# A change to a kernel

A Trainium2 kernel in Tile. Each change is traced through the code before it is run; then its result is given, and at the end why.

## The inputs

From the reference program:

~~~python
kernel_name = 'mk_gnn_preln_d1_gnn_r8_49c34e'
_drawn_inputs = setup_inputs
def setup_inputs(seed: int=0):
    np.random.seed(seed)
    _w = jnp.asarray
    def _rec_inputs():
        import jax
        import jax.numpy as jnp
        _gk = jax.random.key(seed)
        x = -0.000202 + 1 * jax.random.normal(jax.random.fold_in(_gk, 1), (12500, 128), jnp.float32)
        _s = jax.random.randint(jax.random.fold_in(_gk, 2), (200000,), 0, 12500, jnp.int32)
        _d = jax.random.randint(jax.random.fold_in(_gk, 3), (200000,), 0, 12500, jnp.int32)
        _loop = jnp.arange(12500, dtype=jnp.int32)
        src = jnp.concatenate([_s, _d, _loop])
        dst = jnp.concatenate([_d, _s, _loop])
        _o = jnp.argsort(dst, stable=True)
        src = src[_o]
        dst = dst[_o]
        edge_attr_64 = 0.000155561 + 1.00019 * jax.random.normal(jax.random.fold_in(_gk, 11), (412500, 64), jnp.float32)
        return (x, src, dst, edge_attr_64)
    x, src, dst, edge_attr_64 = _rec_inputs()
    def _L0_gnn_setup():
        import jax, jax.numpy as jnp
        import numpy as np
        N_NODES, N_EDGES = (6250, 75000)
        NODE_DIM, EDGE_DIM = (128, 64)
        H, HD = (4, 32)
        key = jax.random.key(seed)
        k = jax.random.split(key, 6)
        node_features = jax.random.normal(k[0], (N_NODES, NODE_DIM), jnp.float32)
        edge_indices = jax.random.randint(k[1], (2, N_EDGES), 0, N_NODES, jnp.int32)
        edge_features = jax.random.normal(k[2], (N_EDGES, EDGE_DIM), jnp.float32)
        W_node = jax.random.normal(k[3], (H * HD, NODE_DIM), jnp.float32) / np.sqrt(NODE_DIM).astype(np.float32)
        W_edge = jax.random.normal(k[4], (H * HD, EDGE_DIM), jnp.float32) / np.sqrt(EDGE_DIM).astype(np.float32)
        a = jax.random.normal(k[5], (H, 3 * HD), jnp.float32)
        return {'node_features': node_features, 'edge_indices': edge_indices, 'edge_features': edge_features, 'W_node': W_node, 'W_edge': W_edge, 'a': a}
    _L0_gnn_all = _L0_gnn_setup()
    _L0_gnn_in = {k: v for k, v in _L0_gnn_all.items() if k in ('W_node', 'W_edge', 'a')}
    del _L0_gnn_all
    return {'x': x, 'src': src, 'dst': dst, 'edge_attr_64': edge_attr_64, 'L0_gnn_W_node': _L0_gnn_in['W_node'], 'L0_gnn_W_edge': _L0_gnn_in['W_edge'], 'L0_gnn_a': _L0_gnn_in['a']}
def setup_inputs(seed=0):
    import zlib
    import numpy as np
    out = dict(_drawn_inputs(seed))
    spreads = {}
    factors = {}
    for name, (base, spread) in spreads.items():
        noise = np.random.default_rng([zlib.crc32(name.encode()), seed]).standard_normal(out[name].shape)
        drawn = base * np.exp(spread * noise) if base else spread * noise
        out[name] = jnp.asarray(drawn.astype(out[name].dtype))
    for name, factor in factors.items():
        out[name] = (out[name] * factor).astype(out[name].dtype)
    return out
~~~

## The kernel

This version passes the check below. Parts that the changes do not touch are left out, as marked.

~~~python
from contextlib import ExitStack
import concourse.bass as bass
import concourse.tile as tile
from concourse import mybir
from concourse.bass import ds
from concourse.masks import make_identity
from concourse._compat import with_exitstack
F32 = mybir.dt.float32
BF16 = mybir.dt.bfloat16
I32 = mybir.dt.int32
AF = mybir.ActivationFunctionType
OP = mybir.AluOpType
AX = mybir.AxisListType
ENG = mybir.EngineType
P = 128
N = 12500
D = 128
E = 412500
K = 64
H = 4
HD = D // H
T = 7
CE = T * P
CT = 2 * T
NCH = -(-E // CE)
LAST = -(-(E - (NCH - 1) * CE) // P)
SB = 4
CB = 2 * SB
NBT = -(-NCH // CB)
NSC = NBT * SB
NC2 = NSC * 2
COLS = NSC * CT
HALF = 4 * P
MB = 2
MC = MB * CB
W = 32
G = 3
NB = -(-N // P)
NQ = NB * (P // W)
GB = 7
XB = 9
XS = 3
R = CB * H
NQT = P // R
AW = HD + 3
HB = HD + 1
EROW = H * AW
ROW = EROW + H
BUF = max(CE, MC * 2 * AW, CB * H * AW)
BANKS = 2
BIG = 2.0**100
EPS = 1e-5
def tiles_of(sc):
    return [T if c < NCH - 1 else LAST for c in (2 * sc, 2 * sc + 1) if c < NCH]
def merges():
    pairs = [(b, b + MB - 1) for b in range(0, NBT - MB, MB)]
    return pairs + [(b, b) for b in range(len(pairs) * MB, NBT)]
def merge_of(b):
    return next((i, j) for i, j in merges() if i <= b <= j)
def chunks_of(first, last):
    return min((last + 1) * CB, NCH) - first * CB
def parts():
    got, b0 = [], 0
    for n in [GB] * 13 + [5, NB - 13 * GB - 5]:
        last = (b0 + n) * P + 2 * W
        b = next((b for _, b in merges() if (b + 1) * CB * CE * N >= last * E), NBT - 1)
        got.append((b0, n, b if b0 + n < NB else NBT - 1))
        b0 += n
    return got
def groups_of(n):
    if n <= 4:
        return [(0, n, 0)]
    return [(0, 4, 0), (n - 4, 4, n - 4)]
@with_exitstack
def kernel_body(
    ctx: ExitStack,
    tc: tile.TileContext,
    x: bass.AP,
    src: bass.AP,
    dst: bass.AP,
    dstc: bass.AP,
    ef: bass.AP,
    w_node: bass.AP,
    w_edge: bass.AP,
    a_col: bass.AP,
    out: bass.AP,
):
    nc = tc.nc
    NG = -(-NC2 // P)
    const = ctx.enter_context(tc.tile_pool(name="const", bufs=1))
    dram = ctx.enter_context(tc.tile_pool(name="dram", bufs=1, space=bass.MemoryType.DRAM))
    table = dram.tile([NB * P, ROW], F32, name="table")
    pens = dram.tile([NC2, CE + 1], F32, name="pens")
    ident = const.tile([P, P], F32, name="ident")
    make_identity(nc, ident)
    rsame = const.tile([P, W], F32, name="rsame")
    tsel = const.tile([P, P // W], F32, name="tsel")
    riota = const.tile([P, W], F32, name="riota")
    nc.gpsimd.iota(riota, pattern=[[1, W]], base=0, channel_multiplier=0,
                   allow_small_or_imprecise_dtypes=True)
    eps = const.tile([P, 1], F32, name="eps")
    nc.gpsimd.memset(eps, EPS)
    rcol = const.tile([P, 1], F32, name="rcol")
    floor = const.tile([P, NC2], F32, name="floor")
    acc = const.tile([P, NQ, AW], F32, name="acc")
    lastm = const.tile([P, NC2, 2], F32, name="lastm")
    new = const.tile([P, NC2], F32, name="new")
    nid = const.tile([P, NC2 // 4], F32, name="nid")
    q0 = const.tile([1, NC2], I32, name="q0")
    least_i = const.tile([1, NC2], I32, name="least_i")
    wa3 = const.tile([P, SB, R], F32, name="wa3")
    ext = const.tile([P, NG, 2], F32, name="ext")
    base = const.tile([1, NC2], F32, name="base")
    bad = const.tile([1, NC2], F32, name="bad")
    left_row = const.tile([1, NSC], F32, name="left_row")
    down = const.tile([1, NSC], F32, name="down")
    nc.gpsimd.iota(down, pattern=[[-1, NSC]], base=NSC, channel_multiplier=0,
                   allow_small_or_imprecise_dtypes=True)
    total = const.tile([1, 1], I32, name="total")
    twb = const.tile([P, 2, 2, R], F32, name="twb")
    nc.gpsimd.memset(twb, 0.0)
    gate = const.tile([P, 1], F32, name="gate")
    sums = const.tile([W, 1], F32, name="sums")
    carry_m = const.tile([P, 1], F32, name="carry_m")
    nc.gpsimd.memset(carry_m, 0.0)
    carry = const.tile([P, AW - 1], F32, name="carry")
    nc.gpsimd.memset(carry, 0.0)
    indices = ctx.enter_context(tc.tile_pool(name="indices", bufs=3))
    def index(b):
        got = []
        for what, name in ((src, "src"), (dst, "dst")):
            t = indices.tile([P, SB * CT], I32, name=name)
            nc.sync.dma_start(t, what[:, b * SB * CT:(b + 1) * SB * CT])
            got.append(t)
        return got
    with (
        tc.manual_schedule(),
        tc.tile_pool(name="prep1", bufs=1) as p1,
        tc.tile_pool(name="prep2", bufs=2) as p2,
        tc.tile_pool(name="prep_ps", bufs=2, space=bass.MemoryType.PSUM) as pps,
    ):
        wn = p1.tile([P, D], F32, name="wn")
        nc.scalar.dma_start(wn, w_node)
        we = p1.tile([P, 2, K], F32, name="we")
        for s in range(2):
            nc.scalar.dma_start(we[:, s, :], w_edge)
        ac = p1.tile([P, 3], F32, name="ac")
        nc.scalar.dma_start(ac, a_col)
        first = p1.tile([P, 1], F32, name="first")
        nc.scalar.activation(first, eps, AF.Sqrt)
        pid = p1.tile([P, 1], I32, name="pid")
        nc.gpsimd.iota(pid, pattern=[[0, 1]], base=0, channel_multiplier=1)
        pr = p1.tile([P, 2], I32, name="pr")
        nc.vector.tensor_scalar(pr[:, 0:1], pid, W - 1, None, op0=OP.bitwise_and)
        nc.vector.tensor_scalar(pr[:, 1:2], pid, 5, None, op0=OP.arith_shift_right)
        prf = p1.tile([P, 2], F32, name="prf")
        nc.vector.tensor_copy(prf, pr)
        nc.vector.tensor_copy(rcol, prf[:, 0:1])
        nc.vector.tensor_scalar(tsel, riota[:, 0:P // W], prf[:, 1:2], None, op0=OP.is_equal)
        nc.vector.tensor_scalar(rsame, riota, rcol, None, op0=OP.is_equal)
        nc.gpsimd.memset(ext, 0.0)
        nc.gpsimd.memset(wa3, 0.0)
        wall = p1.tile([P, ROW], F32, name="wall")
        nc.gpsimd.memset(wall, 0.0)
        rises, pens_sb = [], []
        def load_extents():
            for g in range(NG):
                n = min(P, NC2 - g * P)
                dch = p1.tile([P, CE], I32, name=f"dch{g}")
                nc.sync.dma_start(dch[:n, :], dstc[g * P:g * P + n, :])
                rise = p1.tile([P, CE - 1], I32, name=f"rise{g}")
                pen = p1.tile([P, CE + 1], F32, name=f"pen{g}")
                nc.gpsimd.memset(pen, -BIG)
                rises.append((dch, rise))
                pens_sb.append(pen)
        def extent(g):
            n = min(P, NC2 - g * P)
            (dch, rise), pen = rises[g], pens_sb[g]
            nc.vector.tensor_tensor(rise[:n, :], dch[:n, 1:], dch[:n, :CE - 1], op=OP.subtract)
            nc.vector.tensor_scalar(pen[:n, 1:CE], rise[:n, :], 0.0, -BIG, op0=OP.not_equal, op1=OP.mult)
            nc.sync.dma_start(pens[g * P:g * P + n, :], pen[:n, :])
            nc.vector.tensor_reduce(ext[:n, g, 0:1], dch[:n, :], AX.X, OP.min)
            nc.vector.tensor_reduce(ext[:n, g, 1:2], rise[:n, :], AX.X, OP.min)
        class Rows:
            pass
        sizes = [XS, 2 * XS] + [XB] * ((NB - 3 * XS) // XB)
        sizes += [2 * XS, NB - sum(sizes) - 2 * XS]
        def load_rows(b0, n):
            full = min(n, (N - b0 * P) // P)
            s = Rows()
            s.b0, s.n = b0, n
            s.x = p2.tile([P, XB, D], F32, name="xg", bufs=5)
            nc.sync.dma_start(s.x[:, :full, :],
                              x[b0 * P:(b0 + full) * P, :].rearrange("(b p) d -> p b d", p=P))
            if full < n:
                nc.gpsimd.memset(s.x[:, full, :], 0.0)
                rest = N - (b0 + full) * P
                nc.sync.dma_start(s.x[:rest, full, :], x[(b0 + full) * P:N, :])
            s.stats = p2.tile([P, XB, 2, 3], F32, name="stats", bufs=5)
            s.units = []
            for i0 in range(0, n, XS):
                u = Rows()
                u.s, u.i0, u.m = s, i0, min(XS, n - i0)
                s.units.append(u)
            return s
        def measure(u):
            s = u.s
            for i in range(u.i0, u.i0 + u.m):
                nc.vector.bn_stats(s.stats[:, i, :, :].rearrange("p a b -> p (a b)"), s.x[:, i, :])
            if u is not s.units[-1]:
                return
            n = s.n
            tot = p2.tile([P, XB, 2], F32, name="tot", bufs=5)
            nc.vector.tensor_tensor(tot[:, :n, :], s.stats[:, :n, 0, 1:], s.stats[:, :n, 1, 1:], op=OP.add)
            dif = p2.tile([P, XB], F32, name="dif", bufs=5)
            nc.vector.tensor_tensor(dif[:, :n], s.stats[:, :n, 0, 1], s.stats[:, :n, 1, 1], op=OP.subtract)
            nc.vector.scalar_tensor_tensor(dif[:, :n], dif[:, :n], D / 4.0, dif[:, :n], op0=OP.mult, op1=OP.mult)
            nc.vector.tensor_tensor(dif[:, :n], dif[:, :n], tot[:, :n, 1], op=OP.add)
            s.mean2, s.var = tot[:, :n, 0], dif[:, :n]
            measured.append(s)
        def root(s):
            n = s.n
            s.rstd = p2.tile([P, XB], F32, name="rstd", bufs=5)
            nc.scalar.activation(s.rstd[:, :n], s.var, AF.Sqrt, bias=eps, scale=1.0 / D)
            rooted.append(s)
        def deviate(s):
            n = s.n
            nc.vector.reciprocal(s.rstd[:, :n], s.rstd[:, :n])
            s.shift = p2.tile([P, XB], F32, name="shift", bufs=5)
            nc.vector.scalar_tensor_tensor(s.shift[:, :n], s.mean2, -0.5, s.rstd[:, :n], op0=OP.mult, op1=OP.mult)
        def normalize(u):
            s = u.s
            u.hn = p2.tile([P, XS, D], F32, name="hn", bufs=3)
            for i in range(u.m):
                k = slice(u.i0 + i, u.i0 + i + 1)
                if i == XS - 1 and u.i0 < 2 * XS:
                    nc.vector.tensor_scalar(u.hn[:, i, :], s.x[:, k, :].rearrange("p b d -> p (b d)"),
                                            s.rstd[:, k], s.shift[:, k], op0=OP.mult, op1=OP.add)
                else:
                    nc.scalar.activation(u.hn[:, i, :], s.x[:, k, :].rearrange("p b d -> p (b d)"), AF.Identity,
                                         scale=s.rstd[:, k], bias=s.shift[:, k])
        def turn(u):
            pt = pps.tile([P, XS, P], F32, name="pt")
            for i in range(u.m):
                nc.tensor.transpose(pt[:, i, :], u.hn[:, i, :], ident)
            u.pt = pt
        def keep_turned(u):
            u.hT = p2.tile([P, XS, P], F32, name="hT", bufs=3)
            nc.vector.tensor_scalar(u.hT[:, :u.m, :], u.pt[:, :u.m, :], 0.0, None, op0=OP.max)
        def project(u):
            u.ph = pps.tile([P, XS, ROW], F32, name="ph")
            for i in range(u.m):
                nc.tensor.matmul(u.ph[:, i, :], u.hT[:, i, :], wall, start=True, stop=True)
        def keep_rows(u):
            s = u.s
            if u is s.units[0]:
                s.rows = p2.tile([P, XB, ROW], F32, name="rows")
            rows = s.rows[:, u.i0:u.i0 + u.m, :]
            nc.scalar.copy(rows, u.ph[:, :u.m, :])
            nc.gpsimd.memset(rows[:, :, :EROW].rearrange("p b (h k) -> p b h k", h=H)[:, :, :, HD:HD + 2], 1.0)
            return s if u is s.units[-1] else None
        def write(s):
            nc.scalar.dma_start(table[s.b0 * P:(s.b0 + s.n) * P, :].rearrange("(b p) c -> p b c", p=P),
                                s.rows[:, :s.n, :])
        starts = [sum(sizes[:i]) for i in range(len(sizes))]
        groups, units, measured, rooted = [], [], [], []
        def load_next():
            if len(groups) < len(sizes):
                s = load_rows(starts[len(groups)], sizes[len(groups)])
                groups.append(s)
                units.extend(s.units)
        for _ in range(5):
            load_next()
        ahead = 8
        for u in units[:ahead - 2]:
            measure(u)
            for s in rooted:
                deviate(s)
            rooted.clear()
            for s in measured:
                root(s)
            measured.clear()
        a_diag = p1.tile([P, 3, H], F32, name="a_diag")
        nc.vector.tensor_tensor(a_diag, ac[:, :, None].to_broadcast([P, 3, H]),
                                tsel[:, None, :].to_broadcast([P, 3, H]), op=OP.mult)
        pw = pps.tile([P, D], F32, name="pw", bufs=1)
        nc.tensor.transpose(pw, wn, ident)
        wall_h = wall[:, :EROW].rearrange("p (h k) -> p h k", h=H)
        nc.vector.tensor_copy(wall_h[:, :, :HD], pw.rearrange("p (h d) -> p h d", h=H))
        pa = pps.tile([P, 2 * H], F32, name="pw", bufs=1)
        nc.tensor.matmul(pa, wn, a_diag[:, 0:2, :].rearrange("p j h -> p (j h)"), start=True, stop=True)
        nc.vector.tensor_copy(wall_h[:, :, AW - 1], pa[:, :H])
        nc.vector.tensor_copy(wall[:, EROW:], pa[:, H:])
        full = None
        k = -2
        while k < len(units):
            for s in rooted:
                deviate(s)
            rooted.clear()
            if 0 <= k:
                project(units[k])
            if k + 2 < len(units):
                normalize(units[k + 2])
            for s in measured:
                root(s)
            measured.clear()
            if full:
                write(full)
            if k + 2 < len(units):
                turn(units[k + 2])
                u = units[k + 2]
                if u is u.s.units[-1]:
                    load_next()
            full = keep_rows(units[k]) if 0 <= k else None
            if k + ahead < len(units):
                measure(units[k + ahead])
            if k + 2 < len(units):
                keep_turned(units[k + 2])
            if k == 4:
                early = [index(b) for b in range(2)]
                load_extents()
            k += 1
        write(full)
        nc.scalar.copy(acc.rearrange("p q d -> p (q d)"), carry_m.to_broadcast([P, NQ * AW]))
        pe = pps.tile([P, H], F32, name="pw", bufs=1)
        nc.tensor.matmul(pe, we.rearrange("p s k -> p (s k)"), a_diag[:, 2, :], start=True, stop=True)
        for s in range(2):
            for j in range(SB):
                at = (2 * j + s) * H
                nc.vector.tensor_copy(wa3[s * K:(s + 1) * K, j, at:at + H], pe[s * K:(s + 1) * K, :])
        for g in range(NG):
            extent(g)
        pb = [pps.tile([P, NC2], F32, name=f"pb{k}", bufs=1) for k in range(2)]
        for k in range(2):
            for g in range(NG):
                n = min(P, NC2 - g * P)
                nc.tensor.matmul(pb[k][:, g * P:g * P + n], ext[:n, g, k:k + 1].to_broadcast([n, P]),
                                 ident[:n, :n], start=True, stop=True)
        low = p1.tile([P, NC2], F32, name="low")
        nc.vector.tensor_copy(low, pb[0])
        top = p1.tile([P, NC2], F32, name="top")
        nc.vector.tensor_tensor_scan(top, low, low, 0.0, op0=OP.max, op1=OP.max)
        off = p1.tile([P, NC2], F32, name="off")
        nc.vector.tensor_tensor(off, low, top, op=OP.is_lt)
        nc.vector.scalar_tensor_tensor(off, pb[1], 0.0, off, op0=OP.is_lt, op1=OP.max)
        nc.vector.tensor_copy(bad, off[0:1, :])
        nc.vector.scalar_tensor_tensor(base, bad, -float(W), low[0:1, :], op0=OP.mult, op1=OP.add)
        nc.vector.scalar_tensor_tensor(floor, off, -1e6, low, op0=OP.mult, op1=OP.add)
        bi = p1.tile([P, NC2], I32, name="bi")
        nc.vector.tensor_copy(bi, top)
        nc.vector.tensor_copy(least_i, bi[0:1, :])
        bl = p1.tile([P, NC2], I32, name="bl")
        nc.vector.tensor_scalar(bl, bi, 5, None, op0=OP.arith_shift_right)
        nc.vector.tensor_copy(q0, bl[0:1, :])
        qn = p1.tile([P, NC2], F32, name="qn")
        nc.vector.tensor_copy(qn, bl)
        bm = p1.tile([P, NC2], F32, name="bm")
        nc.vector.tensor_scalar(bl, bi, W - 1, None, op0=OP.bitwise_and)
        nc.vector.tensor_copy(bm, bl)
        later = p1.tile([P, NC2], F32, name="later")
        nc.vector.tensor_scalar(later, bm, rcol, None, op0=OP.is_gt)
        nc.vector.tensor_tensor(qn, qn, later, op=OP.add)
        nc.vector.memset(new[:, 0:1], -BIG)
        nc.vector.tensor_tensor(new[:, 1:], qn[:, 1:], qn[:, :NC2 - 1], op=OP.not_equal)
        last = p1.tile([P, NC2], F32, name="last")
        nc.vector.memset(last, 1.0)
        nc.vector.tensor_copy(last[:, :NCH - 1], new[:, 1:NCH])
        nc.vector.tensor_scalar(new[:, 1:], new[:, 1:], -BIG, None, op0=OP.mult)
        nc.vector.tensor_tensor(lastm[:, :, 1], last, later, op=OP.mult)
        nc.vector.tensor_tensor(lastm[:, :, 0], last, lastm[:, :, 1], op=OP.subtract)
        for a in range(4):
            r = slice(a * W, (a + 1) * W)
            nc.vector.tensor_scalar(nid[r, :], top[r, :].rearrange("p (b a) -> p b a", a=4)[:, :, a], rcol[r, :],
                                    None, op0=OP.add)
    stack = ctx.enter_context(ExitStack())
    work = stack.enter_context(tc.tile_pool(name="work", bufs=1))
    even = stack.enter_context(tc.tile_pool(name="even", bufs=1))
    ps = stack.enter_context(tc.tile_pool(name="ps", bufs=1, space=bass.MemoryType.PSUM))
    bank = ps.tile([P, T * R + W + GB * 4 + NC2 // 4], F32, name="exr")
    ex_ps = bank[:, :T * R].rearrange("p (t r) -> p t r", t=T)
    rows_ps = bank[:, T * R:T * R + W]
    em_ps = bank[:, T * R + W:T * R + W + GB * 4]
    nid_ps = bank[:, T * R + W + GB * 4:]
    nc.scalar.copy(rows_ps, riota)
    nc.scalar.copy(nid_ps, nid)
    hot = work.tile([P, T, CB, W], F32, name="hot")
    class Batch:
        pass
    def load(s):
        c0 = s.b * CB
        s.eft = work.tile([P, SB, CE], F32, name="eft")
        nc.sync.dma_start(s.eft, ef[s.b * SB:(s.b + 1) * SB, :, :].rearrange("j p e -> p j e"))
        s.mem = work.tile([P, 2, CE], F32, name="mem")
        for k in range(2):
            rows = dstc[c0 + 4 * k:c0 + 4 * k + 4, :]
            nc.sync.dma_start(s.mem[:, k, :].bitcast(I32), rows[:, None, :].to_broadcast([4, W, CE]))
        _, at = nc.values_load_multi_w_load_instructions(
            least_i[0:1, c0:c0 + CB], engines=[ENG.SP], min_val=0, max_val=NB * P - W,
            skip_runtime_bounds_check_because="a dst is at most N, and N + W at most NB * P")
        for i, v in enumerate(at):
            r = (i % 4) * W
            nc.sync.dma_start(twb[r:r + W, s.b % 2, i // 4, i * H:(i + 1) * H], table[ds(v, W), EROW:])
        s.hs = (work if s.b % 2 else even).tile([P, SB * CT, ROW], F32, name="hs")
        s.tiles = []
        for t in range(T):
            for sc in range(s.b * SB, (s.b + 1) * SB):
                held = tiles_of(sc) + [0, 0]
                for c in range(2):
                    i = (sc - s.b * SB) * CT + c * T + t
                    if t < held[c]:
                        s.tiles.append(i)
                    else:
                        nc.vector.memset(s.hs[:, i, :], 0.0)
    def gather(s, sums=None):
        if sums is not None:
            nc.gpsimd.tensor_copy(gate[:W, :], sums)
        for i in s.tiles:
            nc.gpsimd.indirect_dma_start(
                out=s.hs[:, i, :], out_offset=None, in_=table[:, :],
                in_offset=bass.IndirectOffsetOnAxis(ap=s.src[:, i:i + 1], axis=0))
    def load_pen(s):
        s.pen = work.tile([R, CE + 1], F32, name="pen")
        rows = pens[s.b * CB:(s.b + 1) * CB, :]
        nc.sync.dma_start(s.pen, rows[:, None, :].to_broadcast([CB, H, CE + 1]))
    def begin(s):
        for k in range(2):
            pair = 2 * s.b + k
            nc.vector.tensor_tensor(s.mem[:, k, :], s.mem[:, k, :].bitcast(I32),
                                    nid_ps[:, pair:pair + 1].to_broadcast([P, CE]), op=OP.is_equal)
        s.z = ps.tile([R, CE], F32, name="z")
        for part in (slice(0, HALF), slice(HALF, CE)):
            for j in range(SB):
                nc.tensor.matmul(s.z[:, part], wa3[:, j, :], s.eft[:, j, part], start=(j == 0), stop=False)
        for part in (slice(0, HALF), slice(HALF, CE)):
            for k in range(2):
                nc.tensor.matmul(s.z[:, part], twb[:, s.b % 2, k, :], s.mem[:, k, part], start=False,
                                 stop=(k == 1))
        dk = work.tile([P, SB * CT], I32, name="dk")
        nc.vector.tensor_scalar(dk, s.dst, W - 1, None, op0=OP.bitwise_and)
        key = work.tile([P, SB * CT], F32, name="key")
        nc.vector.tensor_tensor(key.rearrange("p (c t) -> p c t", t=T), s.dst.rearrange("p (c t) -> p c t", t=T),
                                floor[:, s.b * CB:(s.b + 1) * CB, None].to_broadcast([P, CB, T]), op=OP.subtract)
        nc.vector.tensor_scalar(key, key, float(W), float(W), op0=OP.is_ge, op1=OP.mult)
        nc.vector.tensor_tensor(key, key, dk, op=OP.add)
        for q0 in range(0, s.chunks, 2):
            k = key[:, q0 * T:q0 * T + CT].rearrange("p (q t) -> p q t", t=T)
            nc.vector.tensor_tensor(hot[:, :, q0:q0 + 2, :].rearrange("p t q r -> p q t r"),
                                    rows_ps[:, None, None, :].to_broadcast([P, 2, T, W]),
                                    k[:, :, :, None].to_broadcast([P, 2, T, W]), op=OP.is_equal)
    def weigh(s):
        zst = work.tile([P, T, R], F32, name="zst")
        nc.vector.transpose(zst.rearrange("p t i -> p (t i)"),
                            s.hs[:, :, :EROW].rearrange("p (q t) (h k) -> p t q h k", t=T, h=H)[:, :, :, :, AW - 1])
        att = work.tile([P, BUF], F32, name="a")[:R, :CE]
        def grouped(what, g):
            return what.rearrange("r (t g i) -> r g t i", g=NQT, i=R)[:, g, :, :]
        for g in range(NQT):
            nc.vector.tensor_tensor(grouped(s.z, g), grouped(s.z, g), zst[g * R:(g + 1) * R, :, :], op=OP.add)
            nc.scalar.activation(grouped(att, g), grouped(s.z, g), AF.Identity, scale=0.2)
        nc.vector.tensor_tensor(s.z, s.z, att, op=OP.max)
        up = ps.tile([P, BANKS * 512], F32, name="up")[:R, :CE]
        nc.vector.tensor_tensor_scan(up, s.pen[:, :CE], s.z, 0.0, op0=OP.add, op1=OP.max)
        m = work.tile([P, BUF], F32, name="m")[:R, :CE]
        nc.vector.tensor_tensor_scan(m[:, ::-1], s.pen[:, CE:0:-1], up[:, ::-1], 0.0, op0=OP.add, op1=OP.max)
        nc.vector.tensor_tensor(att, s.z, m, op=OP.subtract)
        both = work.tile([P, 2, T, R], F32, name="both")
        for g in range(NQT):
            nc.scalar.activation(both[g * R:(g + 1) * R, 0, :, :], grouped(att, g), AF.Exp)
        for g in range(NQT):
            nc.vector.scalar_tensor_tensor(both[g * R:(g + 1) * R, 1, :, :], grouped(s.pen[:, 1:], g), -1.0 / BIG,
                                           grouped(m, g), op0=OP.mult, op1=OP.mult)
        nc.vector.transpose(ex_ps.rearrange("p t r -> p (t r)"), both[:, 0, :, :].rearrange("p t r -> p (t r)"))
        nc.vector.transpose(s.hs[:, :, :EROW].rearrange("p (q t) (h k) -> p t q h k", t=T, h=H)[:, :, :, :, AW - 1],
                            both[:, 1, :, :].rearrange("p t r -> p (t r)"))
    def scatter(s):
# ... lines 476 to 478 left out
        for q0 in range(0, s.chunks, step):
            w = min(step, s.chunks - q0)
            for q in range(q0, q0 + w):
                n = held[q]
                rows = by_chunk[:, q, :n, :].rearrange("p t (h k) -> p t h k", h=H)[:, :, :, :HB]
                nc.vector.tensor_tensor(
                    rows, rows, ex_ps[:, :n, q * H:(q + 1) * H, None].to_broadcast([P, n, H, HB]), op=OP.mult)
            pa = ps.tile([P, G * H * AW], F32, name="pa", bufs=2)
            n = held[q0 + w - 1]
# ... lines 488 to 494 left out
    def collect(s, q0, w, pa):
        first, last = merge_of(s.b)
        if s.b + 2 < NBT and q0 + w == s.chunks:
            nc.scalar.copy(sums, pa[:W, 0:1])
        if s.b == first and q0 == 0:
            n = chunks_of(first, last)
            r = work.tile([P, AW * (MC + 1)], F32, name="r")
            merged["r"] = r[:, :AW * (n + 1)].rearrange("p (d c) -> p d c", d=AW)
        for q in range(w):
            at = 1 + (s.b - first) * CB + q0 + q
            for h in range(H):
# ... lines 506 to 509 left out
                else:
                    nc.scalar.copy(to, pa[q * W:(q + 1) * W, k:k + AW])
    def merge(c0, n):
        r = merged["r"]
        flat = (AW - 1) * (n + 1)
        f = ps.tile([P, BANKS * 512], F32, name="up")[:, :flat].rearrange("p (d c) -> p d c", d=AW - 1)
        nc.vector.memset(f[:, :, 0], 0.0)
        m = r[:, AW - 1, 1:n + 1]
        run = work.tile([P, MC + 1], F32, name="run")
        nc.vector.tensor_copy(run[:, 0:1], carry_m)
        mc = work.tile([P, MC], F32, name="mc")
# ... lines 521 to 524 left out
        dif = work.tile([P, 2, MC], F32, name="dif")
        nc.vector.tensor_tensor(dif[:, 0, :n], run[:, 0:n], run[:, 1:n + 1], op=OP.subtract)
        nc.vector.tensor_tensor(dif[:, 0, :n], dif[:, 0, :n], new[:, c0:c0 + n], op=OP.add)
        nc.vector.tensor_tensor(dif[:, 1, :n], m, run[:, 1:n + 1], op=OP.subtract)
        nc.scalar.activation(f[:, :HD + 1, 1:n + 1], dif[:, 0, None, :n].to_broadcast([P, HD + 1, n]), AF.Exp)
        scale = work.tile([P, MC], F32, name="scale")
# ... lines 531 to 535 left out
        val = work.tile([P, CE], F32, name="up")[:, :flat].rearrange("p (d c) -> p d c", d=AW - 1)
# ... lines 537 to 540 left out
        put = work.tile([P, BUF], F32, name="a")[:, :MC * 2 * AW].rearrange("p (c j d) -> p c j d", c=MC, j=2)
        here = ps.tile([P, MC, 2], F32, name="here")[:, :n, :]
# ... lines 543 to 548 left out
        for i0 in range(0, n, CB):
            k = min(CB, n - i0)
            _, got = nc.values_load_multi_w_load_instructions(
                q0[0:1, c0 + i0:c0 + i0 + k], engines=[ENG.DVE], min_val=0, max_val=NQ - 2,
                skip_runtime_bounds_check_because="a dst is at most N, so its column is at most N // W")
            for i, v in enumerate(got):
                cols = acc[:, ds(v, 2), :]
                nc.vector.tensor_tensor(cols, cols, put[:, i0 + i, :, :], op=OP.add)
    def count_windows():
        nc.vector.memset(ext[:, :, 1], 0.0)
        for g in range(NG):
            n = min(P, NC2 - g * P)
            dch = work.tile([P, CE], I32, name="up")
            nc.sync.dma_start(dch[:n, :], dstc[g * P:g * P + n, :])
            nc.vector.tensor_reduce(ext[:n, g, 1:2], dch[:n, :], AX.X, OP.max)
        far = work.tile([P, NG], I32, name="far")
        nc.vector.tensor_tensor(far, ext[:, :, 1], ext[:, :, 0], op=OP.subtract)
        nc.vector.tensor_scalar(far, far, 5, None, op0=OP.arith_shift_right)
        more = work.tile([P, NG], F32, name="more")
        nc.vector.tensor_copy(more, far)
        row = ps.tile([1, NC2], F32, name="here")
        for g in range(NG):
            n = min(P, NC2 - g * P)
            nc.tensor.matmul(row[:, g * P:g * P + n], more[:n, g:g + 1], ident[:n, :n], start=True, stop=True)
        both = work.tile([1, NC2], F32, name="both")
# ... lines 574 to 576 left out
        sum_f = work.tile([1, 1], F32, name="sum_f")
        nc.vector.tensor_reduce(sum_f, left_row, AX.X, OP.add)
        need = work.tile([P, CE], F32, name="up")[0:1, :NC2]
# ... lines 580 to 585 left out
        more_f = work.tile([1, 1], F32, name="more_f")
        nc.vector.tensor_reduce(more_f, both, AX.X, OP.add)
        nc.vector.tensor_scalar(more_f, more_f, 1.0, None, op0=OP.min)
        nc.vector.tensor_tensor(total, more_f, sum_f, op=OP.max)
    def finish(pool, psum, tag, em, b0, n, by_act=False):
        q = slice(b0 * 4, (b0 + n) * 4)
        full = min(n, (N - b0 * P) // P)
        left = N - (b0 + full) * P
        xg = pool.tile([P, GB, D], F32, name="xg")
# ... lines 595 to 600 left out
        rest = pool.tile([P, GB * 4], F32, name="rest")[:, :n * 4]
# ... lines 602 to 605 left out
        wgt = pool.tile([P, BUF], F32, name="a")[:, :GB * 4 * HD].rearrange("p (q d) -> p q d", d=HD)
# ... lines 607 to 609 left out
        po = psum.tile([P, 2, 512], F32, name=tag)[:, :, :2 * GB * HD].rearrange("p k (h b d) -> p k h b d", h=2, d=HD)
        for h in range(H):
            for s in range(4):
                if by_act:
                    nc.scalar.copy(po[s * W:(s + 1) * W, h // 2, h % 2, :n, :], w4[h * W:(h + 1) * W, :n, s, :])
                    continue
                nc.tensor.matmul(po[s * W:(s + 1) * W, h // 2, h % 2, :n, :],
# ... lines 617 to 621 left out
        def store():
            nc.sync.dma_start(out[b0 * P:(b0 + full) * P, :].rearrange("(b p) d -> p b d", p=P), xg[:, :full, :])
            if full < n:
                nc.sync.dma_start(out[(b0 + full) * P:N, :], xg[:left, full, :])
        return store
    batches = {}
    def batch(b):
        if b not in batches:
            s = batches[b] = Batch()
            s.b = b
            s.chunks = min(CB, NCH - b * CB)
        return batches[b]
    stores = []
    with tc.manual_schedule():
        for b in range(-1, NBT):
            if b == -1:
                for k in range(2):
                    batch(k).src, batch(k).dst = early[k]
                load_pen(batch(0))
            elif b + 2 < NBT:
                batch(b + 2).src, batch(b + 2).dst = index(b + 2)
            if b + 1 < NBT:
                load(batch(b + 1))
# ... lines 645 to 663 left out
            for b0, n, behind in parts():
                if behind == b:
                    stores.append(finish(work, ps, "up", em_ps, b0, n, b + 2 < NBT))
        for store in stores:
            store()
    stack.close()
    stack = ctx.enter_context(ExitStack())
    work = stack.enter_context(tc.tile_pool(name="rest", bufs=1))
    ps = stack.enter_context(tc.tile_pool(name="rest_ps", bufs=1, space=bass.MemoryType.PSUM))
    def window():
        neg_big = work.tile([P, 1], F32, name="neg_big")
        nc.vector.memset(neg_big, -BIG)
        ones = work.tile([1, P], F32, name="ones")
        nc.vector.memset(ones, 1.0)
        rsum = work.tile([P, P // W, W], F32, name="rsum")
        nc.vector.tensor_copy(rsum, rsame[:, None, :].to_broadcast([P, P // W, W]))
        tn = work.tile([P, NB, H], F32, name="tn")
        nc.sync.dma_start(tn, table[:, EROW:].rearrange("(b p) h -> p b h", p=P))
        tq = work.tile([P, NQ], F32, name="tq")
        for s in range(P // W):
            ptn = ps.tile([P, NB], F32, name="pz")
# ... lines 685 to 689 left out
        hit = work.tile([1, NSC], F32, name="hit")
        nc.vector.scalar_tensor_tensor(hit, left_row, 0.0, down, op0=OP.is_gt, op1=OP.mult)
        first = work.tile([1, 1], F32, name="first")
        nc.vector.tensor_reduce(first, hit, AX.X, OP.max)
        sel = work.tile([1, NSC], F32, name="sel")
        nc.vector.tensor_scalar(sel, down, first, None, op0=OP.is_equal)
        got = work.tile([1, 3], F32, name="got")
        rows = [base.rearrange("p (s c) -> p s c", c=2)[:, :, c] for c in range(2)]
        for i, row in enumerate([left_row] + rows):
            nc.vector.tensor_tensor(hit, sel, row, op=OP.mult)
            nc.vector.tensor_reduce(got[:, i:i + 1], hit, AX.X, OP.add)
        nc.vector.tensor_tensor(left_row, left_row, sel, op=OP.subtract)
        start = work.tile([1, 2], F32, name="start")
        nc.vector.scalar_tensor_tensor(start, got[:, 0:1].to_broadcast([1, 2]), float(W), got[:, 1:3],
                                       op0=OP.mult, op1=OP.add)
        none = work.tile([1, 1], F32, name="none")
        nc.vector.tensor_scalar(none, first, 0.0, 1e6, op0=OP.is_equal, op1=OP.mult)
        nc.vector.tensor_scalar(start, start, none, None, op0=OP.add)
        vals = work.tile([1, 3], I32, name="vals")
        nc.vector.tensor_scalar(first, first, -1.0, float(NSC), op0=OP.mult, op1=OP.add)
        nc.vector.tensor_scalar(vals[:, 0:1], first, float(NSC - 1), None, op0=OP.min)
        low = work.tile([1, 2], F32, name="low")
        nc.vector.tensor_scalar(low, start, float(W * (NQ - 2)), 0.0, op0=OP.min, op1=OP.max)
        nc.vector.tensor_copy(vals[:, 1:3], low)
        nc.vector.tensor_scalar(vals[:, 1:3], vals[:, 1:3], 5, None, op0=OP.arith_shift_right)
# ... lines 715 to 717 left out
        eft = work.tile([P, CE], F32, name="eft")
        nc.sync.dma_start(eft, ef[ds(sc, 1), :, :].rearrange("o p e -> p (o e)"))
        src_w = work.tile([P, CT], I32, name="src_w")
        nc.sync.dma_start(src_w, src.rearrange("p (s t) -> p s t", t=CT)[:, ds(sc, 1), :])
        dw = work.tile([P, CT], I32, name="dst_w")
        nc.sync.dma_start(dw, dst.rearrange("p (s t) -> p s t", t=CT)[:, ds(sc, 1), :])
        hs = work.tile([P, CT, ROW], F32, name="hs")
        for t in range(CT):
# ... lines 726 to 729 left out
        pst = ps.tile([P, 2], F32, name="pz")
        nc.tensor.matmul(pst, ones, start, start=True, stop=True)
        stc = work.tile([P, 2], F32, name="stc")
        nc.vector.tensor_copy(stc, pst)
        rel = work.tile([P, 2, T], F32, name="rel")
        nc.vector.tensor_tensor(rel, dw.rearrange("p (c t) -> p c t", c=2),
                                stc[:, :, None].to_broadcast([P, 2, T]), op=OP.subtract)
        far = work.tile([P, 2, T], F32, name="far")
        nc.vector.tensor_scalar(far, rel, float(W), float(W), op0=OP.is_ge, op1=OP.mult)
# ... lines 739 to 741 left out
        key_w = work.tile([P, CT], F32, name="key_w")
        nc.vector.tensor_tensor(key_w, far.rearrange("p c t -> p (c t)"), dw, op=OP.add)
        sti = work.tile([P, 2], I32, name="sti")
        nc.vector.tensor_copy(sti, stc)
        nc.vector.tensor_scalar(sti, sti, W - 1, None, op0=OP.bitwise_and)
        rem = work.tile([P, 2], F32, name="rem")
        nc.vector.tensor_copy(rem, sti)
        mask = work.tile([P, 2, 2], F32, name="mask")
        nc.vector.tensor_scalar(mask[:, :, 0], rem, rcol, None, op0=OP.is_le)
        nc.vector.tensor_scalar(mask[:, :, 1], rem, rcol, None, op0=OP.is_gt)
        hmask = work.tile([P, 2, H, 2], F32, name="hmask")
        nc.vector.tensor_tensor(hmask, mask[:, :, None, :].to_broadcast([P, 2, H, 2]),
                                tsel[:, None, :, None].to_broadcast([P, 2, H, 2]), op=OP.mult)
        hot = work.tile([P, CT, W], F32, name="hot")
        nc.vector.tensor_tensor(hot, riota[:, None, :].to_broadcast([P, CT, W]),
                                key_w[:, :, None].to_broadcast([P, CT, W]), op=OP.is_equal)
        pen = work.tile([P, CT, W], F32, name="pen")
        nc.scalar.activation(pen, hot, AF.Identity, scale=BIG, bias=neg_big)
        pz = ps.tile([P, CE], F32, name="pz2")
        for part in (slice(0, HALF), slice(HALF, CE)):
            nc.tensor.matmul(pz[:W, part], wa3[:, 0, :], eft[:, part], start=True, stop=True)
        ze = work.tile([W, CE], F32, name="ze")
        nc.vector.tensor_copy(ze, pz[:W, :])
        pzt = ps.tile([P, T, W], F32, name="pz")
        for t in range(T):
            nc.tensor.transpose(pzt[:, t, :], ze[:, t * P:(t + 1) * P], ident[:W, :W])
        z = work.tile([P, CT, H], F32, name="z")
# ... lines 769 to 773 left out
        pt = ps.tile([P, 4, P], F32, name="pt")
# ... lines 775 to 777 left out
        hot_t = work.tile([P, 4, P], F32, name="hot_t")
        nc.scalar.copy(hot_t, pt)
        fade = work.tile([P, 2, 2], F32, name="fade")
        d = work.tile([P, 2, 2, H, 2], F32, name="d")
        for c in range(2):
            g = work.tile([P, T, H, W], F32, name="g")
# ... lines 784 to 786 left out
            pg = ps.tile([P, T * P], F32, name="pg")
            for i in range(T):
                nc.tensor.transpose(pg[:, i * P:(i + 1) * P], g[:, i, :, :].rearrange("p h r -> p (h r)"), ident)
            zmax = work.tile([P, 1], F32, name="zmax")
# ... lines 791 to 793 left out
            u = work.tile([P, 2], F32, name="u")
            nc.vector.scalar_tensor_tensor(u, tt, zmax, mask[:, c, :], op0=OP.add, op1=OP.mult)
            tm = work.tile([P, 2, 2], F32, name="tm")
            nc.vector.tensor_copy(tm[:, 0, :], tt)
            nc.vector.tensor_tensor(tm[:, 1, :], mm, u, op=OP.max)
            nc.vector.tensor_tensor(fade[:, c, :], mm, tm[:, 1, :], op=OP.subtract)
            nc.vector.tensor_copy(mm, tm[:, 1, :])
            nc.vector.tensor_tensor(d[:, c, :, :, :], tm[:, :, None, :].to_broadcast([P, 2, H, 2]),
                                    hmask[:, c, None, :, :].to_broadcast([P, 2, H, 2]), op=OP.mult)
        nc.scalar.activation(fade, fade, AF.Exp)
        dr = work.tile([P, 2, 2 * H], F32, name="dr")
        nc.vector.tensor_reduce(dr, d.rearrange("p c k h j -> p c (k h) j"), AX.X, OP.add)
        pe = ps.tile([P, CT + 2, 2 * H], F32, name="pe")
# ... lines 807 to 809 left out
        bd = work.tile([P, 2, 4, 2 * H], F32, name="bd")
# ... lines 811 to 817 left out
        att = work.tile([P, CT, H], F32, name="att")
        nc.vector.tensor_tensor(att, pe[:, :CT, :H], z, op=OP.add)
        nc.vector.scalar_tensor_tensor(att, att, 0.2, att, op0=OP.mult, op1=OP.max)
        nc.vector.tensor_tensor(att, att, pe[:, :CT, H:], op=OP.subtract)
        nc.vector.tensor_scalar(att, att, 0.0, None, op0=OP.min)
        for c in range(2):
            nc.scalar.activation(hs4[:, c * T:(c + 1) * T, :, HD], att[:, c * T:(c + 1) * T, :], AF.Exp)
        pa = ps.tile([P, 2, H * AW], F32, name="pa")
        pas = work.tile([P, 2, H * AW], F32, name="pas")
        t2 = ps.tile([P, 2, AW], F32, name="pt")
        for c in range(2):
# ... lines 829 to 831 left out
            for i in range(T):
                k = i % 4
                nc.tensor.matmul(pa[k * W:(k + 1) * W, c, :], hot[:, c * T + i, :],
                                 hs[:, c * T + i, :EROW],
                                 start=(i < 4), stop=(i + 4 >= T), tile_position=(0, k * W))
        nc.scalar.copy(pas, pa)
        for h in range(H):
            nc.tensor.matmul(t2[h * W:(h + 1) * W, :, :], rsame, pas[:, :, h * AW:(h + 1) * AW],
                             start=True, stop=True, tile_position=(0, h * W))
        for c in range(2):
            cols = acc[:, ds(q[c], 2), :AW - 1]
            t3 = work.tile([P, 2, AW - 1], F32, name="t3")
# ... lines 844 to 848 left out
        rest = work.tile([1, 1], F32, name="left")
        nc.vector.tensor_reduce(rest, left_row, AX.X, OP.max)
        done = work.tile([1, 1], I32, name="done")
        nc.vector.tensor_scalar(done, rest, 0.0, None, op0=OP.is_le)
        rounds = nc.values_load(done[0:1, 0:1], min_val=0, max_val=1)
        with tc.For_i(0, rounds, 1):
            for b0 in range(0, NB, GB):
                finish(work, ps, "pg", ps.tile([P, GB * 4], F32, name="pz"), b0, min(GB, NB - b0))()
# ... lines 857 to 859 left out
def kernel(x, src, dst, edge_attr_64, L0_gnn_W_node, L0_gnn_W_edge, L0_gnn_a):
# ... lines 861 to 863 left out
    def padded(v, fill):
        full = np.full((NC2 * CE,) + v.shape[1:], fill, v.dtype)
        full[:E] = v
        return full
    s = padded(np.asarray(src), 0).reshape(COLS, P)
    d = padded(np.asarray(dst), N)
    f = padded(np.asarray(edge_attr_64), 0).reshape(NSC, 2, CE, K).transpose(0, 1, 3, 2)
    arrays = {
        "x": np.ascontiguousarray(x),
        "src": np.ascontiguousarray(s.T),
        "dst": np.ascontiguousarray(d.reshape(COLS, P).T),
        "dstc": d.reshape(NC2, CE),
        "ef": np.ascontiguousarray(f).reshape(NSC, P, CE),
# ... lines 877 to 882 left out
    args = [nc.dram_tensor(f"in_{k}", v.shape, mybir.dt.from_np(v.dtype), kind="ExternalInput").ap()
            for k, v in arrays.items()]
    args.append(nc.dram_tensor("out_0", (N, D), F32, kind="ExternalOutput").ap())
# ... lines 886 to 890 left out
~~~

## The check

Each version is built for the chip and then run in the instruction-level simulator with its race detector on. The run must end, and the outputs must be finite and agree with the reference within bounds. A version can fail by a data race, a semaphore race, a deadlock, NaN or inf, wrong values, a read of memory that it has not written, or a refusal by the build. The simulator fills memory that was never written with NaN and refuses most reads of bytes that still belong to an earlier tile. Tile gives a tile its slot at its first write; tiles of one tag take their slots in the order in which the code first writes them, while other ready work may be reordered; a deadlock over slots is found when the kernel is built.

## Change 1, to the kernel above

~~~diff
--- before.py
+++ after.py
@@ -176,7 +176,7 @@
         def extent(g):
             n = min(P, NC2 - g * P)
             (dch, rise), pen = rises[g], pens_sb[g]
-            nc.vector.tensor_tensor(rise[:n, :], dch[:n, 1:], dch[:n, :CE - 1], op=OP.subtract)
+            nc.vector.tensor_tensor(rise[:n, :], dch[:n, 1:], shifted[g][:n, :], op=OP.subtract)
             nc.vector.tensor_scalar(pen[:n, 1:CE], rise[:n, :], 0.0, -BIG, op0=OP.not_equal, op1=OP.mult)
             nc.sync.dma_start(pens[g * P:g * P + n, :], pen[:n, :])
             nc.vector.tensor_reduce(ext[:n, g, 0:1], dch[:n, :], AX.X, OP.min)
@@ -254,7 +254,7 @@
         def keep_rows(u):
             s = u.s
             if u is s.units[0]:
-                s.rows = p2.tile([P, XB, ROW], F32, name="rows")
+                s.rows = p2.tile([P, XB, ROW], F32, name="rows", bufs=3)
             rows = s.rows[:, u.i0:u.i0 + u.m, :]
             nc.scalar.copy(rows, u.ph[:, :u.m, :])
             nc.gpsimd.memset(rows[:, :, :EROW].rearrange("p b (h k) -> p b h k", h=H)[:, :, :, HD:HD + 2], 1.0)
@@ -321,6 +321,12 @@
                 load_extents()
             k += 1
         write(full)
+        shifted = []
+        for g in range(NG):
+            n = min(P, NC2 - g * P)
+            shifted.append(pps.tile([P, 1024], F32, name="dst", bufs=1)[:, :CE - 1])
+            nc.scalar.copy(shifted[g][:n, :], rises[g][0][:n, :CE - 1])
+            extent(g)
         nc.scalar.copy(acc.rearrange("p q d -> p (q d)"), carry_m.to_broadcast([P, NQ * AW]))
         pe = pps.tile([P, H], F32, name="pw", bufs=1)
         nc.tensor.matmul(pe, we.rearrange("p s k -> p (s k)"), a_diag[:, 2, :], start=True, stop=True)
@@ -328,8 +334,6 @@
             for j in range(SB):
                 at = (2 * j + s) * H
                 nc.vector.tensor_copy(wa3[s * K:(s + 1) * K, j, at:at + H], pe[s * K:(s + 1) * K, :])
-        for g in range(NG):
-            extent(g)
         pb = [pps.tile([P, NC2], F32, name=f"pb{k}", bufs=1) for k in range(2)]
         for k in range(2):
             for g in range(NG):
~~~

### Trace

1. The diff, hunk by hunk.
 - `extent`: the second operand of the subtract becomes `shifted[g][:n, :]` instead of `dch[:n, :CE - 1]`.
 - `keep_rows`: the SBUF tag `rows` in `p2` goes from the pool's two slots to `bufs=3`.
 - After `write(full)`: a list `shifted`, a new tag `dst` in the PSUM pool `pps`, shape `[P, 1024]` F32, `bufs=1`, cut to `CE - 1`; a ScalarE copy from `rises[g][0]`; then `extent(g)`.
 - The later `for g in range(NG): extent(g)` goes away.

2. Constants. `CE = 7*128 = 896`. `NCH = ceil(412500/896) = 461`. `CB = 8`, so `NBT = 58`, `NSC = 232`, `NC2 = 464`, and `NG = ceil(464/128) = 4`. `AW = 35`, `EROW = 140`, `ROW = 144`. For g = 0, 1, 2 n is 128; for g = 3 it is 80.

3. Names and first reads. `extent` reads `shifted` as a closure name; every call now comes after `shifted.append`. `rises` is filled by `load_extents()` at k == 4, long before. Trip g = 0: the copy writes `[:128, :895]`, and the subtract reads `[:128, :895]` against `dch[:128, 1:]`, also 895 wide. Trip g = 3: 80 rows on both sides. Every element read has been written.

4. Operands. The copy reads I32 from SBUF and writes F32, a 4-byte dtype, into PSUM. Is the subtract legal with one PSUM input? The Trainium skill's PSUM page allows a VectorE instruction one tensor input from PSUM; here `dch` and `rise` are in SBUF, so the limit is met. Ids are at most 12500, exact in fp32, and VectorE computes in fp32 anyway, so `rise` keeps the same values. The view crosses a bank boundary (895 * 4 = 3580 bytes), but the one-bank limit stated there is for a matmul output, not for these engines.

5. Slot reuse of `dst`. With one slot, tile g + 1 must wait for the release of tile g. Its only reader is the subtract in `extent(g)`, issued before the copy for g + 1. So the order is copy 0, subtract 0, copy 1, subtract 1, up to 3: no cycle. VectorE and ScalarE meet on the bank only through Tile's dependencies.

6. Moving `extent` earlier. `ext` was cleared by `nc.gpsimd.memset(ext, 0.0)` during preparation, and is next read by the `pb` matmuls, still after all four trips. `pens` is written in DRAM before `load_pen(batch(0))` as formerly. No wait disappears with the removed loop, as the same tiles carry the dependencies.

7. `rows` with three slots. One tile is `XB * ROW * 4 = 5184` bytes. The growth is 5184 bytes per partition. The large items of this phase are `acc` 54880, twelve dch/rise/pen tiles about 43000, `xg` 23040, nine NC2-wide tiles 16704, the three `rows` slots 15552, hn and hT 9216, with the constants near 20 KiB; the sum stays well under about 208 KiB. That hunk closes without trouble.

8. PSUM of the pool `prep_ps`, whose default is `bufs=2`, each slot padded to banks of 2 KiB:
 - `pt`: 3*128*4 = 1536 bytes, 1 bank, 2 slots: 2 banks.
 - `ph`: 3*144*4 = 1728 bytes, 1 bank, 2 slots: 2 banks.
 - `pw`: at most 512 bytes, `bufs=1`: 1 bank; the three uses share the tag.
 - `pb0`, `pb1`: 464*4 = 1856 bytes, `bufs=1` each: 2 banks.
 Before the change that is 7 banks. `dst` is 1024*4 = 4096 bytes, exactly 2 banks, one slot. The new sum is 9 banks, or 18 KiB.

9. Could `dst` share space with an existing tag? It has its own name, and without `offset=` slots are shared only within one tag; no other `pps.tile` uses `dst`. Could `pt`, `ph` or `pb` space be given back in time? They are tags of the same pool, open until the `with` ends, and each tag holds its own slots. The later pool `ps` opens only after this one closes: exr 1, z 2, up 2, pa 2, here 1 makes exactly 8, which agrees with adding tags up this way. The skill's PSUM page gives 8 banks of 2 KiB per partition, so 9 do not fit.

10. Weighing. The data flow, the operand placement and the single-slot order all hold, and the SBUF growth is small. The PSUM demand of 9 banks against 8 does not depend on any schedule and is met at allocation, before anything runs. The forecast is a refusal by the build for lack of PSUM space.

Verdict before the run: the build refuses it (chance of passing: 6 in 100).

### Result

The version was refused by the build.

~~~text
ValueError: Not enough space for pool "prep_ps" with 18 kb per partition, max_allocated=0 in MemoryType.PSUM. There was 8 banks left
  Pool allocated at kernel.py:140
  line 891, in kernel: kernel_body(tc, *args)
~~~

## Trying a fix

Step 8 found this: the message's 18 kb for `prep_ps` are its nine banks, against the 8 left. The two added by `dst` tip it. `pb0` and `pb1` are first written after the last `extent`, so one two-bank `dst` tile can hold both.

~~~diff
--- before.py
+++ after.py
@@ -335,5 +335,6 @@
                 at = (2 * j + s) * H
                 nc.vector.tensor_copy(wa3[s * K:(s + 1) * K, j, at:at + H], pe[s * K:(s + 1) * K, :])
-        pb = [pps.tile([P, NC2], F32, name=f"pb{k}", bufs=1) for k in range(2)]
+        pb_both = pps.tile([P, 2, 512], F32, name="dst", bufs=1)
+        pb = [pb_both[:, k, :NC2] for k in range(2)]
         for k in range(2):
             for g in range(NG):
~~~

The pool now needs `pt` 2, `ph` 2, `pw` 1 and `dst` 2, which is 7 banks. Each `pb` half starts on a bank boundary, and its 464 columns stay inside that bank. The first `pb` matmul waits for the subtract of trip 3, which precedes it, so no cycle arises. SBUF, with three `rows` slots, comes to roughly 187 thousand bytes per partition. What remains is a hidden fault in the mixed-type subtract, which looks unlikely. Chance of passing: 91 in 100.

The patched version passed the check.

The run confirms that the shared two-bank `dst` tile cures the fault and that the mixed-type subtract gives right values; the patched version was not run on a chip. It keeps every part of the change; the first `pb` matmul now also waits until the last `dst` tile is released. The moved `extent` calls and the three `rows` slots passed together, so neither is proven alone.

## Why change 1 failed

The Trainium skill's PSUM page gives eight banks of 2 KiB per partition, and without `offset=` every tag of an open pool holds its own padded slots at once, whether or not their uses overlap in time. Before the change the subtract took both inputs from SBUF, so the pool needed only 7 banks and one was spare; `dst` adds two, which makes nine. The slice `[:, :CE - 1]` does not shrink the tile, and even a tile of only `CE - 1` columns would not save a bank, since its 3,580 bytes still take two.

On a chip. The build refuses this version, so no program exists and nothing reaches a chip.

The trace in hindsight. The forecast of the trace was right. Steps 8 and 9 decided it: the first by adding up the pool's tags, the second by noting that without `offset=` slots are shared only within one tag. That rule also points to the repair, since a tag may serve two uses that follow each other. The patched version keeps the moved `extent` calls, the PSUM operand and `bufs=3`, so the doubts closed in steps 4 to 7 did not fail there either.

To carry over. When a change adds a PSUM tag, or gives one more slots or a larger tile, and no tile is placed by `offset=`, round each slot of every tag in the PSUM pools open at once up to whole 2 KiB banks and compare the sum with eight, even if the new tile is dead before another tag is first written.
